# A change to a kernel

A Trainium2 kernel in raw Bass. Each change is traced through the code before it is run; then its result is given, and at the end why.

## The inputs

From the reference program:

~~~python
kernel_name = 'mk_xattn_seq_d4_seqx_r4_111c97'
~~~

The reference program's inputs, by name, type and shape:

~~~text
x: float32 [16, 256, 256]
ctx_1024: float32 [16, 77, 256]
mask_1x1xSxS_ik0: int32 [1, 1, 256, 256]
L0_xattn_mq_w: float32 [16, 256, 16]
L0_xattn_mq_b: float32 [16, 16]
L0_xattn_mk_w: float32 [16, 256, 16]
L0_xattn_mk_b: float32 [16, 16]
L0_xattn_mv_w: float32 [16, 256, 16]
L0_xattn_mv_b: float32 [16, 16]
L0_xattn_m_proj_w: float32 [256, 256]
L0_xattn_m_proj_b: float32 [256]
L0_xattn_cq_w: float32 [16, 256, 16]
L0_xattn_cq_b: float32 [16, 16]
L0_xattn_ck_w: float32 [16, 256, 16]
L0_xattn_ck_b: float32 [16, 16]
L0_xattn_cv_w: float32 [16, 256, 16]
L0_xattn_cv_b: float32 [16, 16]
L0_xattn_c_proj_w: float32 [256, 256]
L0_xattn_c_proj_b: float32 [256]
L0_xattn_f_w1: float32 [256, 1024]
L0_xattn_f_b1: float32 [1024]
L0_xattn_f_w2: float32 [1024, 256]
L0_xattn_f_b2: float32 [256]
L0_xattn_ln1_g: float32 [256]
L0_xattn_ln1_b: float32 [256]
L0_xattn_ln2_g: float32 [256]
L0_xattn_ln2_b: float32 [256]
L0_xattn_ln3_g: float32 [256]
L0_xattn_ln3_b: float32 [256]
L1_xattn_sa_wq: float32 [256, 256]
L1_xattn_sa_bq: float32 [256]
L1_xattn_sa_wk: float32 [256, 256]
L1_xattn_sa_bk: float32 [256]
L1_xattn_sa_wv: float32 [256, 256]
L1_xattn_sa_bv: float32 [256]
L1_xattn_sa_wo: float32 [256, 256]
L1_xattn_sa_bo: float32 [256]
L1_xattn_ca_wq: float32 [256, 256]
L1_xattn_ca_bq: float32 [256]
L1_xattn_ca_wk: float32 [256, 256]
L1_xattn_ca_bk: float32 [256]
L1_xattn_ca_wv: float32 [256, 256]
L1_xattn_ca_bv: float32 [256]
L1_xattn_ca_wo: float32 [256, 256]
L1_xattn_ca_bo: float32 [256]
L1_xattn_ln1_g: float32 [256]
L1_xattn_ln1_b: float32 [256]
L1_xattn_ln2_g: float32 [256]
L1_xattn_ln2_b: float32 [256]
L1_xattn_ln3_g: float32 [256]
L1_xattn_ln3_b: float32 [256]
L1_xattn_router_w: float32 [256, 8]
L1_xattn_router_b: float32 [8]
L1_xattn_e_w1: float32 [8, 256, 1024]
L1_xattn_e_b1: float32 [8, 1024]
L1_xattn_e_w2: float32 [8, 1024, 256]
L1_xattn_e_b2: float32 [8, 256]
L2_xattn_sa_wq: float32 [256, 256]
L2_xattn_sa_bq: float32 [256]
L2_xattn_sa_wk: float32 [256, 256]
L2_xattn_sa_bk: float32 [256]
L2_xattn_sa_wv: float32 [256, 256]
L2_xattn_sa_bv: float32 [256]
L2_xattn_sa_wo: float32 [256, 256]
L2_xattn_sa_bo: float32 [256]
L2_xattn_ca_wq: float32 [256, 256]
L2_xattn_ca_bq: float32 [256]
L2_xattn_ca_wk: float32 [256, 256]
L2_xattn_ca_bk: float32 [256]
L2_xattn_ca_wv: float32 [256, 256]
L2_xattn_ca_bv: float32 [256]
L2_xattn_ca_wo: float32 [256, 256]
L2_xattn_ca_bo: float32 [256]
L2_xattn_ff_w1: float32 [1024, 256]
L2_xattn_ff_b1: float32 [1024]
L2_xattn_ff_w2: float32 [256, 1024]
L2_xattn_ff_b2: float32 [256]
L2_xattn_ln1_g: float32 [256]
L2_xattn_ln1_b: float32 [256]
L2_xattn_ln2_g: float32 [256]
L2_xattn_ln2_b: float32 [256]
L2_xattn_ln3_g: float32 [256]
L2_xattn_ln3_b: float32 [256]
L3_xattn_Wq: float32 [256, 256]
L3_xattn_bq: float32 [256]
L3_xattn_Wk: float32 [256, 256]
L3_xattn_bk: float32 [256]
L3_xattn_Wv: float32 [256, 256]
L3_xattn_bv: float32 [256]
L3_xattn_Wo: float32 [256, 256]
L3_xattn_ln_gamma: float32 [256]
L3_xattn_ln_beta: float32 [256]
~~~

## The kernel

This version passes the check below. Parts that the changes do not touch are left out, as marked.

~~~python
from contextlib import ExitStack
import numpy as np
import concourse.bass as bass
import concourse.mybir as mybir
F32, BF16 = mybir.dt.float32, mybir.dt.bfloat16
I32, U32 = mybir.dt.int32, mybir.dt.uint32
ALU = mybir.AluOpType
ACT = mybir.ActivationFunctionType
AX = mybir.AxisListType
P = 128
B, S, D = 16, 256, 256
H, HD = 16, 16
C = 77
FF, E = 1024, 8
LANES = 2
NB = 2 * LANES
TRIPS = B // NB
KT = D // P
FT = FF // P
QT = S // P
NPART = 3
# ... lines 22 to 28 stand in the diff
SH = 6
LEAD = 8.0
NEG = -float(2 ** 100)
SCALE = HD ** -0.5
class Token:
    def __init__(self, line, k, back=0):
        self.line, self.k, self.back = line, k, back
# ... lines 36 to 38 left out
class Late:
    def __init__(self):
        self.tokens = ()
class Line:
    def __init__(self, sem, step, ahead):
        self.sem, self.step, self.ahead, self.n = sem, step, ahead, 0
    def count(self):
        self.n += 1
# ... lines 47 to 54 stand in the diff
        self.owner = {}
# ... lines 56 to 62 stand in the diff
    def do(self, engine, emit):
        line = self.line(f"{engine}_done", engine, 1)
        self.queue[engine].append(("do", emit, line))
        return line.count()
    def quiet(self, engine, emit):
        self.queue[engine].append(("do", emit, None))
    def dma(self, engine, stream, emit):
        line = self.line(f"dma_{stream}", engine, 16)
        self.queue[engine].append(("do", emit, line))
        return line.count()
    def dma_ahead(self, stream, emit):
# ... lines 74 to 77 left out
        self.queue["gpsimd"].append(("next", emit, line))
        self.before.append(("next", emit, line))
        return line.count()
    def wait_ahead(self, token):
        self.queue["gpsimd"].append(("wait", (token,), True))
        self.before.append(("wait", token, None))
    def wait(self, engine, *tokens, alone=None):
        self.queue[engine].append(("wait", tokens, engine in ("sync", "gpsimd") if alone is None else alone))
    def emit(self, block):
        for engine in self.ENGINES:
            getter = {"sync": block.sync, "tensor": block.tensor, "scalar": block.scalar,
                      "vector": block.vector, "gpsimd": block.gpsimd}[engine]
            getter(lambda eng, engine=engine: self.run(engine, eng))
    def run(self, engine, eng):
        for name, line in self.lines.items():
            if self.owner[name] == engine and line.ahead and (engine != "gpsimd" or line.step == 1):
                eng.sem_inc(line.sem, line.n * line.step)
        if engine == "gpsimd":
            for kind, what, line in self.before:
                if kind == "next":
                    what(0).then_inc(line.sem, line.step)
                else:
                    eng.wait_ge(what.line.sem, what.k * what.line.step)
                    eng.sem_inc(self.carrier[engine], 1)
        with eng.Fori(0, self.trips) as i:
# ... lines 103 to 105 left out
            for kind, what, line in self.queue[engine]:
                if kind != "wait":
                    ins = what(following if kind == "next" else i)
                    if line is not None:
                        ins.then_inc(line.sem, line.step)
                    continue
                for t in flat(what):
# ... lines 113 to 117 left out
                    eng.wait_ge(t.line.sem, i * (t.line.n * t.line.step) + level * t.line.step)
                    if line:
                        eng.sem_inc(self.carrier[engine], 1)
        for name, line in self.lines.items():
            if self.owner[name] == engine and name.startswith("dma_"):
                eng.wait_ge(line.sem, (self.trips + line.ahead) * line.n * line.step)
# ... lines 124 to 131 left out
class Buffer:
    def __init__(self, ap):
        self.ap, self.ready, self.carried = ap, (), Late()
        self.free = (self.carried,)
    def written(self, *tokens):
        self.ready, self.free = tokens, ()
# ... lines 138 to 141 left out
class View:
    def __init__(self, base, ap):
        self.base, self.ap = base, ap
# ... lines 145 to 150 left out
    def written(self, *tokens):
        self.base.written(*tokens)
    def read(self, *tokens):
        self.base.read(*tokens)
class Ring:
    def __init__(self, aps):
        self.buffers, self.at = [Buffer(ap) for ap in aps], 0
# ... lines 158 to 162 left out
class Work:
    def __init__(self, nc, ctx, name, loop, tiles, psum_of=None):
        self.nc, self.ctx, self.name, self.loop = nc, ctx, name, loop
        self.nt, self.t = tiles, tiles * P
        self.all = []
        if psum_of is not None:
            self.sc, self.pj = psum_of.sc, psum_of.pj
            self.pv = self.psum("pv", [1])
    def sb(self, name, shape, dt=F32):
        return whole(self.ctx.enter_context(self.nc.sbuf_tensor(f"{self.name}_{name}", shape, dt)))
    def buffer(self, name, shape, dt=F32):
# ... lines 174 to 176 left out
    def ring(self, name, n, shape, dt=F32):
        r = Ring([self.sb(f"{name}{k}", shape, dt) for k in range(n)])
        self.all += r.buffers
        return r
# ... lines 181 to 205 left out
def to_features(w, x, scale=None, bias=None, engine="scalar"):
    nc, loop = w.nc, w.loop
    dst = w.xt.next()
    loop.wait(engine, dst.free)
    puts = []
    for b in range(w.nt // QT):
# ... lines 212 to 218 left out
        loop.wait(engine, turned)
# ... lines 220 to 230 left out
        bank.free = (put,)
# ... lines 232 to 234 left out
def normalise(w, x, out):
    nc, loop = w.nc, w.loop
    st, mv, rs = w.ln_stats, w.ln_moments, w.ln_rstd
    loop.wait("vector", x.ready, st.free)
    for t in range(w.nt):
        got = loop.do("vector", lambda i, t=t: nc.vector.bn_stats(st.ap[:, t, :], x.ap[:, t, :]))
    loop.wait("vector", got, mv.free, alone=True)
    for t in range(w.nt):
        got = loop.do("vector", lambda i, t=t: nc.vector.bn_aggr(mv.ap[:, t, :], st.ap[:, t, :]))
    st.free = (got,)
    loop.wait("gpsimd", got, rs.free)
# ... lines 246 to 254 left out
    mv.free = rs.free = (put,)
# ... lines 256 to 258 left out
    nc, loop = w.nc, w.loop
# ... lines 260 to 266 left out
    nc, loop = w.nc, w.loop
# ... lines 268 to 287 left out
    bank.free = (r1,)
# ... lines 289 to 293 left out
    rest.free = (p3,)
    parts.each = (p1, p2, p3)
    parts.written(p3)
def send_parts(w, parts, scratch, n, name):
    nc, loop = w.nc, w.loop
    put_v = scratch.ap[:, 0:D * n].rearrange("s (m p t) -> s p m t", m=KT, p=P)
    loop.wait("sync", scratch.free)
    sent = []
# ... lines 302 to 308 left out
def stack_parts(w, scratch, stacked, n, runs, name):
    nc, loop = w.nc, w.loop
    get_v = scratch.ap[:, 0:D * n].rearrange("s (d x) -> s d x", d=HD)
    loop.wait("sync", stacked.free)
    for first, count, same in runs:
        rows = slice(first * HD, (first + count) * HD)
        if same is None:
            src, last = get_v[0:count], count - 1
        else:
            src, last = get_v[same:same + 1].broadcast_to([count, HD, H * n]), same
# ... lines 319 to 321 left out
    scratch.free = (back,)
# ... lines 323 to 326 left out
    nc, loop = w.nc, w.loop
    bank = w.pj.next()
    loop.wait("tensor", bank.free, x.ready)
    for j, (at, keys) in enumerate(tiles):
# ... lines 331 to 340 left out
    bank.free = (put,)
    values.written(put)
def attend(w, qs, ks, values, n, causal, mask, heads_t, bv):
    nc, loop = w.nc, w.loop
# ... lines 345 to 378 left out
        bank.free = (r,)
        return r
    def shift_rows(got_max):
# ... lines 382 to 386 left out
        maxima.free = (tr,)
        nm, rest = w.shift, w.rest.ap[0:H, 0, :]
        src = bank.ap[0:H, 0, 0:S]
# ... lines 390 to 394 left out
        bank.free = (r1,)
# ... lines 396 to 399 left out
        w.rest.free = (p3,)
# ... lines 401 to 404 left out
        nm.free = (back,)
# ... lines 406 to 436 left out
        for kt, (kn, q0, qn, at) in enumerate(spans):
# ... lines 438 to 442 left out
        pr.free = (mm,)
# ... lines 444 to 468 left out
    qs.free = ks.free = (scored,)
    values.free = (mm,)
# ... lines 471 to 489 left out
        bank.free = (mu,)
    for raw in raws:
        raw.free = (tr,)
# ... lines 493 to 499 left out
    normed.free = (tr,)
# ... lines 501 to 504 left out
    bank.free = (put,)
# ... lines 506 to 508 left out
    nc, loop = w.nc, w.loop
# ... lines 510 to 523 left out
        bank.free = (put,)
# ... lines 525 to 529 left out
    nc, loop = w.nc, w.loop
# ... lines 531 to 536 left out
    nc, loop = w.nc, w.loop
# ... lines 538 to 551 left out
        bank.free = (put,)
# ... lines 553 to 556 left out
def route(w, rw, rb, xt, pick):
    nc, loop = w.nc, w.loop
# ... lines 559 to 568 left out
    per_tile = lambda a: a.unsqueeze(2).broadcast_to([P, w.nt, E])
    def v(emit, *waits):
        loop.wait("vector", *waits)
        return loop.do("vector", emit)
    a = v(lambda i: nc.vector.tensor_tensor(
        logit, bank.ap[:, 0, 0:w.nt * E].rearrange("p (t e) -> p t e", e=E),
        rb.unsqueeze(1).broadcast_to([P, w.nt, E]), ALU.add), mm)
    bank.free = (a,)
# ... lines 577 to 589 left out
        at = loop.do("vector", lambda i, t=t: nc.vector.max_index(r["at"][:, t, :], r["top"][:, t, :], prob[:, t, :]))
    d = v(lambda i: nc.vector.tensor_tensor(r["gap"], r["top"][:, :, 1], r["top"][:, :, 0], ALU.subtract))
    v(lambda i: nc.vector.tensor_copy(pick.ap[:, :, 0:2], r["at"][:, :, 0:2]), at, pick.free)
# ... lines 593 to 597 left out
    a = v(lambda i: nc.vector.tensor_tensor(pick.ap[:, :, 3], r["e2"], pick.ap[:, :, 2], ALU.mult), a)
    pick.written(a)
def chain(engine, sem):
    count = [0]
    def link(ins):
        count[0] += 1
# ... lines 604 to 610 stand in the diff
    many = n_tiles // 2
    x = sb("x", [P, many, D])
    x_v = x_dram.rearrange("(i m) (q p) d -> i p (m q) d", m=many // QT, p=P)
    here = sb("here", [P, many, 2], U32)
    pick = sb("pick", [P, n_tiles, 4])
    before, ones = sb("before", [P, P]), sb("ones", [P, P])
    iota_e, steps = sb("iota_e", [P, E]), sb("steps", [P, S // 16])
    group_no = sb("group_no", [1, GROUPS])
    chosen = [sb(f"chosen{k}", [P, n_tiles, E]) for k in range(2)]
    member = sb("member", [P, n_tiles, E])
    total, row = sb("total", [P, n_tiles, E]), sb("row", [P, n_tiles, E])
# ... lines 622 to 625 left out
    hit = sb("hit", [P, n_tiles, E])
    rows_f, rows_u = sb("rows_f", [P, n_tiles, 2]), sb("rows_u", [P, n_tiles, 2], U32)
    passed = sb("passed", [1, GROUPS, E - 1])
    owner_f, owner_i = sb("owner_f", [1, GROUPS]), sb("owner_i", [1, GROUPS], I32)
    within = whole(ctx.enter_context(nc.psum_tensor("place_within", [P, n_tiles * E], F32)))
    sums = whole(ctx.enter_context(nc.psum_tensor("place_sums", [P, n_tiles * E], F32)))
# ... lines 632 to 639 stand in the diff
                     (before, a["before"]), (ones, a["ones"]), (iota_e, a["iota"].partition_broadcast(P)),
                     (steps, a["steps"].partition_broadcast(P)), (group_no, a["group_no"].partition_broadcast(1))]
            for dst, src in loads:
                eng.dma_start(dst, src).then_inc(loaded, 16)
            eng.wait_ge(rows_done, 1)
            eng.dma_start(rows_dram.rearrange("t p s -> p t s"), rows_u).then_inc(loaded, 16)
            eng.dma_start(owner_dram, owner_i).then_inc(loaded, 16)
            eng.wait_ge(loaded, 16 * (len(loads) + 2))
        @block.gpsimd
        def _(eng):
            eng.wait_ge(rows_done, 1)
            with eng.Fori(0, n_tiles // many) as i:
                eng.dma_start(x, x_v[i]).then_inc(x_loaded, 16)
                eng.tensor_copy(here, rows_u[:, bass.ds(i * many, many), :]).then_inc(waits, 1)
                eng.wait_ge(waits, i * 2 + 1)
                eng.sem_inc(waits, 1)
                eng.wait_ge(x_loaded, (i + 1) * 16)
                eng.sem_inc(x_waits, 1)
                for t in range(many):
                    for k in range(2):
                        eng.indirect_dma_start(
                            sorted_dram, bass.IndirectOffsetOnAxis(ap=here[:, t, k:k + 1], axis=0),
                            x[:, t, :], None).then_inc(sent, 16)
                eng.wait_ge(sent, (i + 1) * (32 * many))
        @block.tensor
        def _(eng):
            eng.wait_ge(member_done, 1)
            eng.matmul(within, before, member.rearrange("p t e -> p (t e)"), start=True, stop=True)
            eng.matmul(sums, ones, member.rearrange("p t e -> p (t e)"), start=True, stop=True).then_inc(summed, 1)
        @block.vector
        def _(eng):
            link = chain(eng, steps_done)
            eng.wait_ge(loaded, 16 * 6)
            for k in range(2):
                link(eng.tensor_tensor(chosen[k], iota_e.unsqueeze(1).broadcast_to([P, n_tiles, E]),
                                       pick[:, :, k:k + 1].broadcast_to([P, n_tiles, E]), ALU.is_equal))
            eng.tensor_tensor(member, chosen[0], chosen[1], ALU.add).then_inc(member_done, 1)
            eng.wait_ge(summed, 1)
            link(eng.tensor_copy(total, by_tile(sums)))
            link(eng.tensor_copy(scan[0], total))
            at, stride = 0, 1
            while stride < n_tiles:
                x, y = scan[at], scan[1 - at]
                link(eng.tensor_copy(y[:, 0:stride, :], x[:, 0:stride, :]))
                link(eng.tensor_tensor(y[:, stride:n_tiles, :], x[:, stride:n_tiles, :],
                                       x[:, 0:n_tiles - stride, :], ALU.add))
                at, stride = 1 - at, 2 * stride
            upto = scan[at]
            link(eng.tensor_tensor(over, upto[:, n_tiles - 1, :].unsqueeze(2).broadcast_to([P, E, S // 16]),
                                   steps.unsqueeze(1).broadcast_to([P, E, S // 16]), ALU.is_gt))
            link(eng.tensor_reduce(groups, over, AX.X, ALU.add))
            link(eng.tensor_copy(ends[0], groups))
            last, stride = 0, 1
            while stride < E:
                x, y = ends[last], ends[1 - last]
                link(eng.tensor_copy(y[:, 0:stride], x[:, 0:stride]))
                link(eng.tensor_tensor(y[:, stride:E], x[:, stride:E], x[:, 0:E - stride], ALU.add))
                last, stride = 1 - last, 2 * stride
            end = ends[last]
            link(eng.tensor_tensor(base, end, groups, ALU.subtract))
            link(eng.tensor_scalar(base, base, float(GROUP), None, ALU.mult))
            link(eng.tensor_tensor(row, upto, total, ALU.subtract))
            link(eng.tensor_tensor(row, row, base.unsqueeze(1).broadcast_to([P, n_tiles, E]), ALU.add))
            link(eng.tensor_tensor(row, by_tile(within), row, ALU.add))
            for k in range(2):
                link(eng.tensor_tensor(hit, chosen[k], row, ALU.mult))
                link(eng.tensor_reduce(rows_f[:, :, k], hit, AX.X, ALU.add))
            link(eng.tensor_copy(rows_u, rows_f))
            link(eng.tensor_tensor(passed, end[0:1, 0:E - 1].unsqueeze(1).broadcast_to([1, GROUPS, E - 1]),
                                   group_no.unsqueeze(2).broadcast_to([1, GROUPS, E - 1]), ALU.is_le))
            link(eng.tensor_reduce(owner_f, passed, AX.X, ALU.add))
            eng.tensor_copy(owner_i, owner_f).then_inc(rows_done, 1)
class Constants:
    def __init__(self, nc, ctx, name):
        self.nc, self.ctx, self.name, self.loads, self.fills = nc, ctx, name, [], []
    def sb(self, name, shape, dt=F32):
        return whole(self.ctx.enter_context(self.nc.sbuf_tensor(f"{self.name}_{name}", shape, dt)))
    def weight(self, name, src):
        rows, cols = src.shape
        t = self.sb(name, [P, rows // P, cols])
        self.loads.append((t[:, :, :], src.rearrange("(k p) n -> p k n", p=P)))
        return t
    def load(self, name, shape, src, dt=F32):
        t = self.sb(name, shape, dt)
        self.loads.append((t[tuple(slice(None) for _ in shape)], src))
# ... lines 725 to 745 stand in the diff
def attention_buffers(w, c, dram, width):
    w.tok = w.ring("tok", 4, [P, QT, D])
    w.xt = w.ring("xt", 1, [P, KT, S])
    w.parts_q = w.buffer("parts_q", [P, NPART, KT, S], BF16)
    w.parts_k = w.buffer("parts_k", [P, NPART, KT, S], BF16)
    w.rest = w.buffer("rest", [P, KT, S])
# ... lines 752 to 759 left out
    w.prob = w.ring("prob", 2, [P, 4, width])
    w.raw = w.ring("raw", 2, [P, 2 * S])
    w.normed = w.buffer("normed", [P, QT, D])
    w.recip = w.sb("recip", [P, QT, H])
    w.heads_t = w.buffer("heads_t", [P, KT, S])
    w.ctx_t = w.buffer("ctx_t", [P, KT, C])
    w.loaded = w.buffer("loaded", [P, QT, D])
# ... lines 767 to 769 left out
    for values, ks in ((w.values, w.ks), (w.ctx_values, w.ctx_ks)):
        c.fill(values.ap[:, :, :, HD:HD + 1], 1.0)
        c.fill(values.ap[:, :, :, HD + 1:32], 0.0)
        c.fill(ks.ap[STACK:STACK + NPART, :, :], 1.0)
# ... lines 774 to 797 left out
def cross_attention(w, wt, xt, heads_t):
    q_bias, _, v_bias = wt["biases"]
# ... lines 800 to 823 left out
def post_norm_into(w, x, out, gain, shift):
    yield from normalise(w, x, out)
    gain_and_shift(w, out, gain, shift)
    yield 0, 2, 0
def post_norm(w, x, gain, shift):
    out = w.tok.next()
    yield from post_norm_into(w, x, out, gain, shift)
    return out
def fetch(w, buf, stream, ahead, emit):
    loop = w.loop
    loop.wait("gpsimd", buf.free)
    if ahead:
        buf.written(loop.dma_ahead(f"{w.name}_{stream}_ahead", emit))
        buf.first.tokens = buf.ready
    else:
        buf.written(loop.dma("gpsimd", f"{w.name}_{stream}", emit))
# ... lines 840 to 844 left out
def fetch_tokens(w, src, b):
    at, ahead = next_sequence(b)
    fetch(w, w.loaded, "x", ahead, lambda i: w.nc.gpsimd.dma_start(w.loaded.ap, src(at)(i)))
def fetch_context(w, ctx_t, b):
    at, ahead = next_sequence(b)
    fetch(w, w.ctx_t, "ctx", ahead, lambda i: w.nc.gpsimd.dma_start(w.ctx_t.ap, ctx_t(at)(i)))
def store(w, x, dst, name):
    nc, loop = w.nc, w.loop
    loop.wait("sync", x.ready)
    x.read(loop.dma("sync", f"{w.name}_{name}", lambda i: nc.sync.dma_start(dst(i), x.ap)))
def sequence(ap, b):
    v = ap.rearrange("(i b) (q p) d -> i b p q d", b=NB, p=P)
    return lambda i: v[i, b]
def pairs(ap):
    v = ap.rearrange("(i b) (q p) d -> i p (b q) d", b=NB, p=P)
    return lambda i: v[i]
# ... lines 861 to 868 stand in the diff
    owner_dram = scratch("group_expert", [1, GROUPS], I32)
    sorted_dram = scratch("sorted_in", [GROUPS * GROUP, D])
    result_dram = scratch("sorted_out", [GROUPS * GROUP, D])
    dram = [{"q": scratch(f"q_parts{b}", [NPART, D * S], BF16), "k": scratch(f"k_parts{b}", [NPART, D * S], BF16),
             "c": scratch(f"ctx_k_parts{b}", [NPART, D * C], BF16),
# ... lines 874 to 877 left out
    def common(c):
        packed = c.load("columns", [P, len(COLUMNS)], cols)
        column = lambda name: packed[:, COLUMNS.index((name, 0)):COLUMNS.index((name, 0)) + sum(n == name for n, _ in COLUMNS)]
        identf = c.load("identity", [P, P], a["identity"])
        return column, identf
    def row(c, name):
        r = c.load("row_" + name, [P, D], rows[ROWS.index(name)].partition_broadcast(P))
        return r[:, :]
    def attention_weights(c, column, layer, at, names, bias_names, out_bias):
        wt = {k: c.weight(f"{layer}_{at}_{k}", a[n]) for k, n in zip("qkvo", names)}
        wt["biases"] = [column(n) for n in bias_names]
        wt["out_bias"] = row(c, out_bias) if out_bias else None
        return wt
    def attention_works(ctx, c, loop, identf, name, width):
        shared = Work(nc, ctx, name, loop, QT)
        common_psum(shared)
        loop.next_trip = c.load("next_trip", [1, TRIPS], a["next_trip"].partition_broadcast(1), I32)
        minus_half = c.sb("minus_half", [P, QT])[:, :]
        c.fill(minus_half, -0.5)
        identb = c.sb("identb", [P, P], BF16)[:, :]
        works = []
        for b in range(LANES):
            w = Work(nc, ctx, f"{name}{b}", loop, QT, psum_of=shared)
            w.identf, w.identb, w.minus_half = identf[:, :], identb, minus_half
            attention_buffers(w, c, dram[b], width)
            loaded_ahead(w.loaded)
# ... lines 904 to 913 stand in the diff
        L0c = attention_weights(c, column, "l0", "cross", ["L0_xattn_cq_w", "L0_xattn_ck_w", "L0_xattn_cv_w", "L0_xattn_c_proj_w"],
                                ["L0_xattn_cq_b", "L0_xattn_ck_b", "L0_xattn_cv_b"], "L0_xattn_c_proj_b")
        f1, f2 = c.weight("f1", a["L0_xattn_f_w1"]), c.weight("f2", a["L0_xattn_f_w2"])
        f_b2 = row(c, "L0_xattn_f_b2")
        n1 = lambda q: f"L1_xattn_{q}"
        L1 = {at: attention_weights(c, column, "l1", at, [n1(f"{at}_w{k}") for k in "qkvo"],
                                    [n1(f"{at}_b{k}") for k in "qkv"], n1(f"{at}_bo")) for at in ("sa", "ca")}
        ln = {k: row(c, n1(k)) for k in ("ln1_g", "ln1_b", "ln2_g", "ln2_b")}
        rw = c.weight("router", a["L1_xattn_router_w"])
        rb = c.load("router_b", [P, E], a["L1_xattn_router_b"].partition_broadcast(P))
        causal_f = c.load("causal", [P, 2, P], a["causal"])
        mask_b = c.sb("mask_b", [P, 2, P], BF16)
        for w in works:
            w.pick = w.buffer("pick", [P, QT, 4])
            w.route = {n: w.sb("route_" + n, sh, d) for n, sh, d in [
                ("logit", [P, QT, E], F32), ("prob", [P, QT, E], F32), ("max", [P, QT], F32), ("sum", [P, QT], F32),
                ("rsum", [P, QT], F32), ("top", [P, QT, E], F32), ("at", [P, QT, E], U32), ("gap", [P, QT], F32),
                ("e2", [P, QT], F32), ("one_e2", [P, QT], F32)]}
# ... lines 932 to 948 stand in the diff
            x = yield from attention_layer(w, L0s, "self", xt, w.loaded, mask, True, L0c)
            fetch_tokens(w, lambda b: sequence(a["x"], b), b)
            xt = yield from pre_norm(w, x, column("L0_xattn_ln2_g"), column("L0_xattn_ln2_b"))
            x = yield from attention_layer(w, L0c, "cross", xt, x)
            xt = yield from pre_norm(w, x, column("L0_xattn_ln3_g"), column("L0_xattn_ln3_b"))
# ... lines 954 to 959 stand in the diff
            x = yield from attention_layer(w, L1["sa"], "self", xt, x, mask, True, L1["ca"])
            fetch_context(w, ctx_t, b)
            x = yield from post_norm(w, x, ln["ln1_g"], ln["ln1_b"])
            xt = to_features(w, x)
            yield 0.9, 1.2, 0
            x = yield from attention_layer(w, L1["ca"], "cross", xt, x)
            x = yield from post_norm(w, x, ln["ln2_g"], ln["ln2_b"])
            store(w, x, sequence(x1, b), "x1")
            xt = to_features(w, x)
            yield 0.9, 1.2, 0
            yield from route(w, rw, rb[:, :], xt, w.pick)
            store(w, w.pick, lambda i: pick_dram[i * NB + b], "pick")
            yield 0, 1, 0
        take_turns(lane(steps, works[0], 0), lane(steps, works[1], 1), LEAD)
        for w in [shared] + works:
# ... lines 975 to 987 stand in the diff
        w.identf = identf[:, :]
# ... lines 989 to 998 stand in the diff
        in_v = sorted_dram.rearrange("(i g q p) d -> i g p q d", g=UNROLL, q=QT, p=P)
        out_v = result_dram.rearrange("(i g q p) d -> i g p q d", g=UNROLL, q=QT, p=P)
        w1_v = a["L1_xattn_e_w1"].rearrange("e (k p) n -> e p k n", p=P)
        w2_v = a["L1_xattn_e_w2"].rearrange("e (k p) n -> e p k n", p=P)
        expert = {}
        def load(g):
            w1, w2, b1, b2, x = w1s.next(), w2s.next(), b1s.next(), b2s.next(), xs.next()
# ... lines 1006 to 1017 stand in the diff
            w1, w2, b1, b2, x = got
            xt, hid = to_features(w, x, engine="vector"), hidden.next()
            loop.wait("scalar", hid.free, b1.ready)
            for f0 in range(0, FT, 2):
                bank = w.pj.next()
                loop.wait("tensor", bank.free, xt.ready, w1.ready)
                for f in (f0, f0 + 1):
                    for k in range(KT):
                        mm = loop.do("tensor", lambda i, f=f, k=k, bank=bank: nc.tensor.matmul(
                            bank.ap[:, 0, (f % 2) * GROUP:(f % 2 + 1) * GROUP], w1.ap[:, k, f * P:(f + 1) * P],
                            xt.ap[:, k, :], start=(k == 0), stop=(k == KT - 1)))
                loop.wait("scalar", mm)
                for f in (f0, f0 + 1):
                    put = loop.do("scalar", lambda i, f=f, bank=bank: nc.scalar.activation(
                        hid.ap[:, f, :], bank.ap[:, 0, (f % 2) * GROUP:(f % 2 + 1) * GROUP], ACT.Gelu,
                        bias=b1.ap[:, f:f + 1]))
                bank.free = (put,)
            xt.read(mm)
            w1.free, b1.free = (mm,), (put,)
            hid.written(put)
            return hid
        def finish(g, got, hid):
            w1, w2, b1, b2, x = got
            y = ys.next()
            bank = w.pj.next()
            loop.wait("tensor", bank.free, hid.ready, w2.ready)
            for q in range(QT):
                for f in range(FT):
                    mm = loop.do("tensor", lambda i, q=q, f=f: nc.tensor.matmul(
                        bank.ap[:, 0, q * D:(q + 1) * D], hid.ap[:, f, q * P:(q + 1) * P], w2.ap[:, f, :],
                        start=(f == 0), stop=(f == FT - 1)))
            hid.free = w2.free = (mm,)
            loop.wait("vector", mm, b2.ready, y.free)
            put = loop.do("vector", lambda i: nc.vector.tensor_tensor(
                y.ap, bank.ap[:, 0, :].rearrange("p (q n) -> p q n", q=QT),
# ... lines 1053 to 1083 stand in the diff
        mask_q = c.sb("mask_q", [P, QT, S], BF16)
        mask_k = c.sb("mask_k", [P, QT, S], BF16)
        c.emit()
        with nc.semaphore("mask_f_done") as mask_f_done, nc.semaphore("mask_turned") as mask_turned, nc.Block() as block:
            mask_bank = shared.pj.buffers[0].ap
            @block.vector
            def _(eng):
                eng.tensor_copy(works[0].identb, works[0].identf)
                eng.tensor_scalar(mask_f[:, :, :], mask_i[:, :, :], 0.0, NEG, ALU.is_equal, ALU.mult).then_inc(mask_f_done, 1)
                eng.wait_ge(mask_f_done, 1)
                eng.tensor_copy(mask_q[:, :, :], mask_f[:, :, :])
                eng.wait_ge(mask_turned, 1)
                eng.tensor_copy(mask_k[:, :, :], mask_bank[:, 0, :].rearrange("p (k q) -> p k q", k=QT))
            @block.tensor
            def _(eng):
                eng.wait_ge(mask_f_done, 1)
                for k in range(QT):
                    for q in range(QT):
                        ins = eng.transpose(mask_bank[:, 0, k * S + q * P:k * S + (q + 1) * P],
                                            mask_f[:, q, k * P:(k + 1) * P], works[0].identf)
                ins.then_inc(mask_turned, 1)
        for w in works:
            w.pair_rows = w.buffer("pair_rows", [P, 2 * QT], U32)
            w.pair_y = w.buffer("pair_y", [P, 2 * QT, D])
# ... lines 1108 to 1111 left out
        def fetch_pairs(w, b):
            fetch_tokens(w, lambda b: sequence(x1, b), b)
# ... lines 1114 to 1131 left out
        def mix_experts(w):
            x, y, pick = w.loaded, w.pair_y, w.pick
# ... lines 1134 to 1144 left out
            out.written(put)
            yield 0, 1.5, 0
            return out
        def steps(w, b):
            x = yield from mix_experts(w)
            fetch_pairs(w, b)
            x = yield from post_norm(w, x, ln3["g"], ln3["b"])
            xt = to_features(w, x)
            yield 0.9, 1.2, 0
            x = yield from attention_layer(w, L2["sa"], "self", xt, x, (mask_q, mask_k), False, L2["ca"])
            x = yield from post_norm(w, x, ln["ln1_g"], ln["ln1_b"])
            xt = to_features(w, x)
            yield 0.9, 1.2, 0
            x = yield from attention_layer(w, L2["ca"], "cross", xt, x)
            x = yield from post_norm(w, x, ln["ln2_g"], ln["ln2_b"])
# ... lines 1160 to 1162 left out
            add_bias(w, x, f_b2, residual)
            x = w.tok.next()
            context_operands(w, L3)
            fetch_context(w, ctx_t, b)
            yield from feed_forward(w, f1, column(n2("ff_b1")), f2, xt, residual, x)
            x = yield from post_norm(w, x, ln["ln3_g"], ln["ln3_b"])
# ... lines 1169 to 1175 stand in the diff
        for w in [shared] + works:
            w.close()
        with nc.Block() as block:
            loop.emit(block)
class Diagonal:
    def __init__(self, tile):
        self.tile = tile
    def __getitem__(self, _):
        return self.tile
_VECTORS = (["L0_xattn_ln1_g", "L0_xattn_ln1_b", "L0_xattn_ln2_g", "L0_xattn_ln2_b", "L0_xattn_ln3_g",
             "L0_xattn_ln3_b", "L0_xattn_mq_b", "L0_xattn_mk_b", "L0_xattn_mv_b", "L0_xattn_cq_b",
             "L0_xattn_ck_b", "L0_xattn_cv_b", "L0_xattn_f_b1", "L2_xattn_ff_b1"]
            + [f"{l}_xattn_{at}_b{k}" for l in ("L1", "L2") for at in ("sa", "ca") for k in "qkv"]
            + [f"L3_xattn_b{k}" for k in "qkv"])
_TURNED = [n for n in _VECTORS if n[-2:] in ("bq", "bk") or n[-3:-1] == "q_" or n[-4:] in ("mq_b", "mk_b", "cq_b", "ck_b")]
_SIZES = {"L0_xattn_f_b1": FF, "L2_xattn_ff_b1": FF}
COLUMNS = [(n, k) for n in _VECTORS for k in range(_SIZES.get(n, D) // P)]
ROWS = (["L0_xattn_m_proj_b", "L0_xattn_c_proj_b", "L0_xattn_f_b2", "L2_xattn_ff_b2",
         "L3_xattn_ln_gamma", "L3_xattn_ln_beta"]
        + [f"{l}_xattn_{at}_bo" for l in ("L1", "L2") for at in ("sa", "ca")]
        + [f"{l}_xattn_ln{k}_{j}" for l in ("L1", "L2") for k in (1, 2, 3) for j in "gb"])
def kernel(**inputs):
    import concourse.bacc as bacc
    from concourse.bass_utils import run_bass_kernel_spmd
    v = {k: np.asarray(x) for k, x in inputs.items()}
    turn = lambda x: np.moveaxis(x.reshape(x.shape[:-1] + (H, HD)), -1, -2).reshape(x.shape)
    arrays = {"x": v["x"], "mask": v["mask_1x1xSxS_ik0"].reshape(S, S),
              "ctx_t": v["ctx_1024"].reshape(B * C, D).T,
              "columns": np.concatenate([(turn(v[n].reshape(D)) if n in _TURNED else v[n]).reshape(-1, P)
                                         for n in _VECTORS]).T,
              "rows": np.stack([v[n] for n in ROWS]),
              "identity": np.eye(P, dtype=np.float32),
# ... lines 1208 to 1222 left out
    for at in ("sa", "ca"):
# ... lines 1224 to 1241 left out
~~~

## The check

Each version is built for the chip and then run in the instruction-level simulator with its race detector on. The run must end, and the outputs must be finite and agree with the reference within bounds. A version can fail by a data race, a semaphore race, a deadlock, NaN or inf, wrong values, a read of memory that it has not written, or a refusal by the build. The simulator fills memory that was never written with NaN and refuses most reads of bytes that still belong to an earlier tile. The race detector takes semaphore waits and drains, with what follows from them, as order. Queue order serves between TensorE's matmuls and transposes, except in the row-tile case below; on another engine it does not order a compute instruction's write after an earlier compute instruction's read, whatever the distance. It also counts as data races, when nothing orders them, two engines on one PSUM bank and 32-partition quadrant, reads included; two matmuls from different row tiles of one tiling mode into one bank and quadrant; and two Pool instructions in which different Q7 cores both read or both write the same 16 partitions, the cores being counted from each operand's start partition. A wait on an engine's compute instruction covers its earlier compute instructions. Most reads of SBUF or PSUM bytes last written under another tensor's name are refused, padding included.

## Change 1, to the kernel above

~~~diff
--- before.py
+++ after.py
@@ -22,7 +22,7 @@
 STACK = 6 * HD
 EPS = 1e-5
 GROUP = S
-UNROLL = 2
+UNROLL = 4
 GROUPS = -(-(2 * B * S // GROUP + E) // UNROLL) * UNROLL
 SW = 8
 CW = 11
@@ -47,8 +47,8 @@
         return Token(self, self.n)
 class Loop:
     ENGINES = ("sync", "tensor", "scalar", "vector", "gpsimd")
-    def __init__(self, nc, ctx, name, trips):
-        self.nc, self.ctx, self.name, self.trips = nc, ctx, name, trips
+    def __init__(self, nc, ctx, name, trips, unused=()):
+        self.nc, self.ctx, self.name, self.trips, self.unused = nc, ctx, name, trips, unused
         self.queue = {e: [] for e in self.ENGINES}
         self.before = []
         self.lines = {}
@@ -56,7 +56,10 @@
         self.carrier = {e: ctx.enter_context(nc.semaphore(f"{name}_{e}_waits")) for e in self.ENGINES}
     def line(self, name, owner, step):
         if name not in self.lines:
-            sem = self.ctx.enter_context(self.nc.semaphore(f"{self.name}_{name}"))
+            if owner == "gpsimd" and step == 16:
+                sem = self.unused.pop()
+            else:
+                sem = self.ctx.enter_context(self.nc.semaphore(f"{self.name}_{name}"))
             self.lines[name] = Line(sem, step, not (owner == "gpsimd" and step == 16))
             self.owner[name] = owner
         return self.lines[name]
@@ -604,7 +607,7 @@
         ins.then_inc(sem, 1)
         engine.wait_ge(sem, count[0])
     return link
-def place_pairs(nc, ctx, a, pick_dram, rows_dram, owner_dram, x_dram, sorted_dram):
+def place_pairs(nc, ctx, a, pick_dram, rows_dram, owner_dram, x_dram, sorted_dram, x_loaded, sent):
     def sb(name, shape, dt=F32):
         return whole(ctx.enter_context(nc.sbuf_tensor("place_" + name, shape, dt)))
     n_tiles = B * QT
@@ -632,8 +635,8 @@
     by_tile = lambda ap: ap.rearrange("p (t e) -> p t e", e=E)
     with nc.semaphore("place_loaded") as loaded, nc.semaphore("place_member") as member_done, \
             nc.semaphore("place_summed") as summed, nc.semaphore("place_chain") as steps_done, \
-            nc.semaphore("place_rows") as rows_done, nc.semaphore("place_x_loaded") as x_loaded, \
-            nc.semaphore("place_sent") as sent, nc.semaphore("place_waits") as waits, nc.semaphore("place_x_waits") as x_waits, nc.Block() as block:
+            nc.semaphore("place_rows") as rows_done, \
+            nc.semaphore("place_waits") as waits, nc.semaphore("place_x_waits") as x_waits, nc.Block() as block:
         @block.sync
         def _(eng):
             loads = [(pick.rearrange("p (n q) c -> p n (q c)", q=QT), pick_dram.rearrange("n p q c -> p n (q c)")),
@@ -725,21 +728,32 @@
         return t
     def fill(self, ap, value):
         self.fills.append((ap, value))
+    def start(self, loaded):
+        self.loaded = loaded
+        with self.nc.Block() as block:
+            @block.sync
+            def _(eng):
+                for dst, src in self.loads:
+                    eng.dma_start(dst, src).then_inc(loaded, 16)
+    def finish(self):
+        with self.nc.Block() as block:
+            block.sync(lambda eng: eng.wait_ge(self.loaded, 16 * len(self.loads)))
     def emit(self):
         nc = self.nc
-        with nc.semaphore(f"{self.name}_loaded") as loaded, nc.semaphore(f"{self.name}_filled") as filled, \
-                nc.Block() as block:
+        loaded, filled, filled_too = [self.ctx.enter_context(nc.semaphore(f"{self.name}_{n}"))
+                                      for n in ("loaded", "filled", "filled_too")]
+        with nc.Block() as block:
             @block.sync
             def _(eng):
                 for dst, src in self.loads:
                     eng.dma_start(dst, src).then_inc(loaded, 16)
                 eng.wait_ge(loaded, 16 * len(self.loads))
-            @block.gpsimd
-            def _(eng):
-                for k, (ap, value) in enumerate(self.fills):
-                    eng.memset(ap, value).then_inc(filled, 1)
-                    eng.wait_ge(filled, k + 1)
-                eng.wait_ge(filled, len(self.fills))
+            for engine, done, fills in ((block.gpsimd, filled, self.fills[::2]), (block.vector, filled_too, self.fills[1::2])):
+                def fill(eng, done=done, fills=fills):
+                    for k, (ap, value) in enumerate(fills):
+                        eng.memset(ap, value).then_inc(done, 1)
+                        eng.wait_ge(done, k + 1)
+                engine(fill)
 def common_psum(w):
     w.sc = w.psum("scores", [2, 2])
     w.pj = w.psum("project", [1, 1])
@@ -861,8 +875,12 @@
 def by_feature(c, name, packed, at, n):
     return packed[:, at:at + n]
 def build(nc, a, out):
+    with ExitStack() as program:
+        build_phases(nc, a, out, program)
+def build_phases(nc, a, out, program):
     def scratch(name, shape, dt=F32):
         return nc.dram_tensor(name, shape, dt, kind="Internal").ap()
+    unused = [program.enter_context(nc.semaphore(f"gpsimd_dma{k}")) for k in range(30)]
     x1 = scratch("x_moe_in", [B, S, D])
     pick_dram = scratch("pick", [B, P, QT, 4])
     rows_dram = scratch("pair_rows", [B * QT, P, 2], U32)
@@ -904,10 +922,10 @@
             loaded_ahead(w.ctx_t)
             works.append(w)
         return shared, works
-    with ExitStack() as whole_ctx, ExitStack() as ctx:
+    with ExitStack() as ctx:
         c = Constants(nc, ctx, "a_const")
         column, identf = common(c)
-        loop = Loop(nc, ctx, "a", TRIPS)
+        loop = Loop(nc, ctx, "a", TRIPS, unused)
         shared, works = attention_works(ctx, c, loop, identf, "a", S + P)
         L0s = attention_weights(c, column, "l0", "self", ["L0_xattn_mq_w", "L0_xattn_mk_w", "L0_xattn_mv_w", "L0_xattn_m_proj_w"],
                                 ["L0_xattn_mq_b", "L0_xattn_mk_b", "L0_xattn_mv_b"], "L0_xattn_m_proj_b")
@@ -932,17 +950,12 @@
         zeros = c.sb("zeros", [P, D])
         c.fill(zeros[:, :], 0.0)
         c.emit()
-        cleared = whole_ctx.enter_context(nc.semaphore("sorted_cleared"))
         with nc.Block() as block:
             @block.vector
             def _(eng):
                 eng.tensor_copy(works[0].identb, works[0].identf)
                 eng.tensor_copy(mask_b[:, :, :], causal_f[:, :, :])
-            @block.sync
-            def _(eng):
-                rows_each = GROUPS * GROUP // P
-                eng.dma_start(sorted_dram.rearrange("(p r) d -> p r d", p=P),
-                              zeros[:, :].unsqueeze(1).broadcast_to([P, rows_each, D])).then_inc(cleared, 16)
+        cleared_v = sorted_dram.rearrange("(i p r) d -> i p r d", i=TRIPS, p=P)
         mask = (Diagonal(mask_b[:, 0, :]), Diagonal(mask_b[:, 1, :]))
         def steps(w, b):
             xt = yield from pre_norm(w, w.loaded, column("L0_xattn_ln1_g"), column("L0_xattn_ln1_b"))
@@ -954,6 +967,9 @@
             residual = w.tok.next()
             add_bias(w, x, f_b2, residual)
             x = w.tok.next()
+            if b == 0:
+                loop.dma("sync", "cleared", lambda i: nc.sync.dma_start(
+                    cleared_v[i], zeros[:, :].unsqueeze(1).broadcast_to([P, cleared_v.shape[2], D])))
             yield from feed_forward(w, f1, column("L0_xattn_f_b1"), f2, xt, residual, x)
             xt = to_features(w, x)
             yield 0.9, 1.2, 0
@@ -975,13 +991,24 @@
             w.close()
         with nc.Block() as block:
             loop.emit(block)
-        with nc.Block() as block:
-            block.sync(lambda eng: eng.wait_ge(cleared, 16))
+    c_ctx = program.enter_context(ExitStack())
+    cc = Constants(nc, c_ctx, "c_weights")
+    column, identf = common(cc)
+    n2 = lambda q: f"L2_xattn_{q}"
+    L2 = {at: attention_weights(cc, column, "l2", at, [n2(f"{at}_w{k}") for k in "qkvo"],
+                                [n2(f"{at}_b{k}") for k in "qkv"], n2(f"{at}_bo")) for at in ("sa", "ca")}
+    f1, f2 = cc.weight("f1", a[n2("ff_w1")]), cc.weight("f2", a[n2("ff_w2")])
+    f_b2 = row(cc, n2("ff_b2"))
+    ln = {k: row(cc, n2(k)) for k in ("ln1_g", "ln1_b", "ln2_g", "ln2_b", "ln3_g", "ln3_b")}
+    L3 = attention_weights(cc, column, "l3", "cross", [f"L3_xattn_W{k}" for k in "qkvo"],
+                           [f"L3_xattn_b{k}" for k in "qkv"], None)
+    gamma, beta = row(cc, "L3_xattn_ln_gamma"), row(cc, "L3_xattn_ln_beta")
+    ln3 = {k: row(cc, n1(f"ln3_{k}")) for k in "gb"}
+    cc.start(c_ctx.enter_context(nc.semaphore("c_weights_loaded")))
     with ExitStack() as ctx:
-        place_pairs(nc, ctx, a, pick_dram, rows_dram, owner_dram, x1, sorted_dram)
+        place_pairs(nc, ctx, a, pick_dram, rows_dram, owner_dram, x1, sorted_dram, unused.pop(), unused.pop())
     with ExitStack() as ctx:
         c = Constants(nc, ctx, "b_const")
-        identf = c.load("identity", [P, P], a["identity"])
         owner = c.load("owner", [1, GROUPS], owner_dram, I32)
         loop = Loop(nc, ctx, "b", GROUPS // UNROLL)
         w = Work(nc, ctx, "b", loop, QT)
@@ -989,10 +1016,10 @@
         w.xt = w.ring("xt", 2, [P, KT, GROUP])
         xs = w.ring("x", 2, [P, QT, D])
         ys = w.ring("y", 2, [P, QT, D])
-        w1s = w.ring("w1_", UNROLL, [P, KT, FF])
-        w2s = w.ring("w2_", UNROLL, [P, FT, D])
-        b1s = w.ring("b1_", UNROLL, [P, FT])
-        b2s = w.ring("b2_", UNROLL, [P, D])
+        w1s = w.ring("w1_", 2, [P, KT, FF])
+        w2s = w.ring("w2_", 2, [P, FT, D])
+        b1s = w.ring("b1_", 2, [P, FT])
+        b2s = w.ring("b2_", 2, [P, D])
         hidden = w.ring("hidden", 2, [P, FT, GROUP])
         w.pj = w.psum("project", [1] * 8)
         c.emit()
@@ -1006,12 +1033,14 @@
             def w1_load(i):
                 expert[g] = nc.sync.value_load(owner[0:1, bass.ds(i * UNROLL + g, 1)], min_val=0, max_val=E - 1)
                 return nc.sync.dma_start(w1.ap, w1_v[expert[g]])
-            loop.wait("sync", w1.free, w2.free, b1.free, b2.free, x.free)
-            w1.written(loop.dma("sync", f"w1_{g}", w1_load))
-            x.written(loop.dma("sync", f"x_{g}", lambda i: nc.sync.dma_start(x.ap, in_v[i, g])))
-            b1.written(loop.dma("sync", f"b1_{g}", lambda i: nc.sync.dma_start(b1.ap, a["e_b1"][expert[g]])))
-            w2.written(loop.dma("sync", f"w2_{g}", lambda i: nc.sync.dma_start(w2.ap, w2_v[expert[g]])))
-            b2.written(loop.dma("sync", f"b2_{g}", lambda i: nc.sync.dma_start(
+            loop.wait("sync", w1.free)
+            w1.written(loop.dma("sync", f"w1_{g % 2}", w1_load))
+            loop.wait("sync", x.free, b1.free)
+            x.written(loop.dma("sync", f"x_{g % 2}", lambda i: nc.sync.dma_start(x.ap, in_v[i, g])))
+            b1.written(loop.dma("sync", f"b1_{g % 2}", lambda i: nc.sync.dma_start(b1.ap, a["e_b1"][expert[g]])))
+            loop.wait("sync", w2.free, b2.free)
+            w2.written(loop.dma("sync", f"w2_{g % 2}", lambda i: nc.sync.dma_start(w2.ap, w2_v[expert[g]])))
+            b2.written(loop.dma("sync", f"b2_{g % 2}", lambda i: nc.sync.dma_start(
                 b2.ap, a["L1_xattn_e_b2"][expert[g]].partition_broadcast(P))))
             return w1, w2, b1, b2, x
         def hide(got):
@@ -1053,31 +1082,23 @@
                 b2.ap.unsqueeze(1).broadcast_to([P, QT, D]), ALU.add))
             bank.free = b2.free = (put,)
             loop.wait("scalar", put)
-            y.free = (loop.dma("scalar", f"y_{g}", lambda i: nc.scalar.dma_start(out_v[i, g], y.ap)),)
-        got = [load(g) for g in range(UNROLL)]
+            y.free = (loop.dma("scalar", f"y_{g % 2}", lambda i: nc.scalar.dma_start(out_v[i, g], y.ap)),)
+        got = [load(0), load(1)]
         hid = hide(got[0])
         for g in range(UNROLL):
             following = hide(got[g + 1]) if g + 1 < UNROLL else None
             finish(g, got[g], hid)
+            if g + 2 < UNROLL:
+                got.append(load(g + 2))
             hid = following
         w.close()
         with nc.Block() as block:
             loop.emit(block)
     with ExitStack() as ctx:
+        cc.finish()
         c = Constants(nc, ctx, "c_const")
-        column, identf = common(c)
-        loop = Loop(nc, ctx, "c", TRIPS)
+        loop = Loop(nc, ctx, "c", TRIPS, unused)
         shared, works = attention_works(ctx, c, loop, identf, "c", 2 * S)
-        n2 = lambda q: f"L2_xattn_{q}"
-        L2 = {at: attention_weights(c, column, "l2", at, [n2(f"{at}_w{k}") for k in "qkvo"],
-                                    [n2(f"{at}_b{k}") for k in "qkv"], n2(f"{at}_bo")) for at in ("sa", "ca")}
-        f1, f2 = c.weight("f1", a[n2("ff_w1")]), c.weight("f2", a[n2("ff_w2")])
-        f_b2 = row(c, n2("ff_b2"))
-        ln = {k: row(c, n2(k)) for k in ("ln1_g", "ln1_b", "ln2_g", "ln2_b", "ln3_g", "ln3_b")}
-        L3 = attention_weights(c, column, "l3", "cross", [f"L3_xattn_W{k}" for k in "qkvo"],
-                               [f"L3_xattn_b{k}" for k in "qkv"], None)
-        g, s = row(c, "L3_xattn_ln_gamma"), row(c, "L3_xattn_ln_beta")
-        ln3 = {k: row(c, n1(f"ln3_{k}")) for k in "gb"}
         mask_i = works[0].prob.buffers[0].ap[:, 0:QT, 0:S].bitcast(I32)
         mask_f = works[0].prob.buffers[1].ap[:, 0:QT, 0:S]
         c.loads.append((mask_i, a["mask"].rearrange("(q p) k -> p q k", p=P)))
@@ -1169,7 +1190,7 @@
             xt = to_features(w, x)
             yield 0.9, 1.2, 0
             x = yield from attention_layer(w, L3, "cross", xt, x)
-            x = yield from post_norm(w, x, g, s)
+            x = yield from post_norm(w, x, gamma, beta)
             store(w, x, sequence(out, b), "out")
             yield 0, 1, 0
         take_turns(lane(steps, works[0], 0), lane(steps, works[1], 1), LEAD)
~~~

### Trace

1. The hunks, in the diff's order.
- `UNROLL` goes from 2 to 4; this touches `GROUPS`, the phase b trips and the DRAM views.
- `Loop` takes `unused`, and `line` pops a semaphore from it for gpsimd DMA streams.
- `place_pairs` takes `x_loaded` and `sent` as arguments.
- `Constants` gains `start` and `finish`; `emit` keeps its semaphores until `ctx` closes and splits the fills between gpsimd and vector.
- `build` is wrapped in `program`, with 30 semaphores named `gpsimd_dma*`.
- The clearing of `sorted_dram` moves into loop a, as a `cleared` DMA in every trip. The separate block that waited for it goes.
- The phase c weights, columns and identity are loaded by `cc.start` before `place_pairs`; phase b's own `identity` load is deleted.
- Phase b's weight rings have 2 slots, its streams are named by `g % 2`, and loads 2 and 3 are issued after `finish`.
- Phase c calls `cc.finish()` and renames `g, s` to `gamma, beta`.

2. Shapes. The group count is 2*16*256/256 + 8 = 40. Rounded to a multiple of 4 it is 40, as it was with 2. Phase b has 40/4 = 10 trips. `sorted_dram` has 10240 rows. `cleared_v` with i=4, p=128 gives r=20, and loop a has `TRIPS` = 16/4 = 4, so trips 0 to 3 write 2560 rows each and cover all 10240. This closes.

3. Is the clearing finished before the scatter? The line `dma_cleared` has owner sync, n=1 and `ahead` true. Sync adds 16 first and the four trips add 64. The end of `run` waits for (4+1)*1*16 = 80, which only the full set of increments can reach. Overlapping DMAs on this semaphore are harmless, since the only printed wait is for the total. The scatter in `place_pairs` comes in a later block. `zeros` is filled in `c.emit()`, whose fill loops wait on each memset. This closes.

4. Split fills. Could a fill on vector overlap one on gpsimd? Those printed are `HD:HD + 1`, `HD + 1:32`, the rows 96 to 98 of `ks`, `minus_half` and `zeros`, all disjoint. Each engine waits for each memset on its own semaphore. Some lines are left out, and nothing is assumed of them. Vector may write SBUF at partition 96. No printed line gives a fault.

5. The pool of 30 semaphores. Loop a takes x and ctx streams, each plain and `_ahead`, for two lanes, 8 in all; `place_pairs` takes 2. Loop c takes x, ctx and the pair streams, partly left out; 20 remain for it. Each is popped once and never returned, so it starts at 0, as these gpsimd DMA semaphores need. Loop b has only sync and scalar DMAs, so its empty default is never popped.

6. Phase b, order of the code: load 0, load 1, hide 0, hide 1, finish 0, load 2, hide 2, finish 1, load 3, hide 3, finish 2, finish 3. `got[g + 1]` exists each time: at g=1 `got` has 3 entries, at g=2 it has 4.

7. Can two DMAs on `w1_0` be in flight together? Line n=2 and step 16, with 32 added ahead. In trip 0 the load of g=0 takes it to 48 and that of g=2 to 64. Load 2 waits `w1.free`, the matmul of hide 0, which waited for `w1.ready`, so the first DMA had landed. `b1` goes through the Gelu `put`, `w2` through the matmul of finish 0, and `b2` through the vector `put`. In trip 5 the same chain starts at 5*32, with the two loads ending at 208 and 224. In trip 9 they end at 336 and 352, and the end wait is (10+1)*2*16 = 352. `y_0` of g=2 follows a vector wait on `y.free`, the DMA of g=0, then `loop.wait("scalar", put)`. For `x`, part of `to_features` is left out; the buffer's `free` is the guard there. No semaphore race shows.

8. Deadlock in phase b? Load 2 needs hide 0 and finish 0. On TensorE both stand before hide 2, and hide 1 and finish 0 need loads 0 and 1 only. Load 3 needs finish 1, which stands before hide 3. The next trip's load 0 needs finish 2 of this one. There is no cycle.

9. Space. `cc` holds 280 bytes of columns (70 of them), 512 of identity, 8 attention weights at 2048, two rows, 16384 of f1 and f2, and further rows and L3 weights: about 55 KB. Phase b adds about 64 KB. This is far below 208 KiB. Phase c holds the same weights as before.

10. Who waits for what `cc.start` loads? It issues `eng.dma_start(dst, src).then_inc(loaded, 16)` for every entry and has no wait. The only wait is `eng.wait_ge(self.loaded, 16 * len(self.loads))` in `finish`, called as `cc.finish()` at the top of phase c. Are the `cc` tensors read before that? The weights and rows are used in phase c only. The identity is different: `column, identf = common(cc)` rebinds `identf`, and the diff deletes `identf = c.load("identity", [P, P], a["identity"])` from phase b. Phase b keeps `w.identf = identf[:, :]`, which now names the `c_weights` tile.

11. Does phase b read it? `hide` calls `to_features(w, x, engine="vector")`, the transposition of x into feature layout. Its TensorE lines are left out, but the result is waited for as `turned`, and `identf` is the only transpose operand given to `w`. The Trainium skill's tensor-engine page states that a transpose takes identity as its other operand. So TensorE reads the 128x128 identity from the first `hide` on.

12. Could some other wait order that read after the DMA write? Phase b's `c.emit()` uses its own `b_const_loaded` and waits for 16 * 1, for `owner`. `place_pairs` waits on `place_loaded` for its own six loads and two stores. All are later DMAs of the same sync queue. The skill's DMA page says completion is not FIFO per issuing engine, that a later DMA's full semaphore says nothing about the other engines of an earlier one, and that the ordering available is the DMA's own completion semaphore. The `owner` load is one partition wide, so it tells little about a 128-partition load. A block's end does not evidently wait for DMAs either: the old code issued `cleared` in one block and needed a later block with `wait_ge(cleared, 16)`.

13. Does the timing save the values? The identity is the second entry in `cc.loads`, and `place_pairs` takes long, with its scatters. The bytes are most likely in place when read, so neither NaN nor wrong values is expected. The read is still unordered with the write.

14. Weighing. The rings with `g % 2`, the clearing and the semaphore pool close. What remains is the `c_weights` identity, written by a sync DMA whose semaphore is first waited on in phase c, and read by TensorE throughout phase b. It holds on every schedule, as no printed wait covers it. The forecast is a data race in SBUF between the identity load and the first phase b transpose. Some doubt is left for the detector crediting later DMAs of the same queue.

Verdict before the run: it fails with a data race (chance of passing: 13 in 100).

### Result

The version passed the check.

## Why change 1 passed

A near version failed with a data race:

~~~text
RaceCondition: Serialization hazard (Pool instruction with Q7 core 6 writing SBUF partitions 96-111 then Pool instruction with Q7 core 0 writing SBUF partitions 96-111): the earlier instruction is Pool instruction #6 and engine Pool is only synchronized with Pool instructions through #4 when the current instruction issues; two Q7 cores both reading, or both writing, the same 16 SBUF partitions at the same time can corrupt data and hang the Pool engine (seen on trn2 hardware). Make the Pool engine wait for the earlier instruction's completion before it issues the current one.
Earlier instruction:
[cut]
~~~

From that version to this one (the hunks that bear on the fault; 11 others are left out):

~~~diff
--- before.py
+++ after.py
@@ -747,8 +751,7 @@
             for engine, done, fills in ((block.gpsimd, filled, self.fills[::2]), (block.vector, filled_too, self.fills[1::2])):
                 def fill(eng, done=done, fills=fills):
-                    for ap, value in fills:
+                    for k, (ap, value) in enumerate(fills):
                         eng.memset(ap, value).then_inc(done, 1)
-                    if fills:
-                        eng.wait_ge(done, len(fills))
+                        eng.wait_ge(done, k + 1)
                 engine(fill)
 def common_psum(w):
~~~

The easiest place to break is the Pool half of the fills. A full-height fill such as `c.fill(minus_half, -0.5)` starts at partition 0, so core 6 writes partitions 96-111. `c.fill(ks.ap[STACK:STACK + NPART, :, :], 1.0)` starts at partition 96, since `STACK = 6 * HD`, and there core 0 writes those partitions. The tensors are disjoint, yet two cores write the same 16 partitions. The message states that rule and says to wait for the earlier completion.

Here `eng.wait_ge(done, k + 1)` follows every memset. The near version waited once, after its loop. Its message has Pool instruction #6 still open, with Pool synchronized only through #4. Which fills these are is likely, not named.

The identity read in phase b also has order. `cc.start` issues that 128-partition load on sync. Later, on the same queue, come `before` and `ones`, also 128 partitions, and vector waits `eng.wait_ge(loaded, 16 * 6)`. By the skill's DMA page such a load uses all 16 engines, and each increment lands only after every earlier write from its engine. The count can reach 96 only when all six are complete, because the `rows_dram` store waits for `rows_done`. Phase b starts in later blocks.

On a chip. No chip run of this version is shown, and a pass in the simulator leaves that open.

The trace in hindsight. Step 12 went wrong. It dismissed the `place_loaded` loads as "later DMAs of the same sync queue" and applied the warning that completion is not FIFO. That warning concerns a later DMA on fewer engines. `before` and `ones` have 128 partitions, as the identity has, and vector waits for the full 96. The same page says that the increment is strongly ordered behind all earlier writes of its engine. Taking the shapes one by one would have shown this; only the one-partition `owner` load was weighed. Steps 13 and 14 inherit the error, "no printed wait covers it" above all.

Step 4 reached the right closing wait but tested only for disjoint bytes and for gpsimd against vector. It never compared start partitions 0 and 96 on Pool, the hazard that this wait prevents.

In step 7, trip 5 starts at 192 with the 32 added ahead, not at 5*32; its later values, 208, 224, 336 and 352, are right.

To carry over. When a DMA's own wait moves past a reader, check whether a full wait on a later DMA of the same queue uses every engine that the first one used. When Pool memsets are split or reordered, compare their start partitions and keep a completion wait between those that put different cores on the same 16 partitions.
